# Expert stage of the feed-forward part: sorted token tiles handled two at a time, with one shared transpose and two half-height down projections

A Trainium2 kernel in raw Bass, reviewed for correctness before it was run.

## The reference

~~~python
import numpy as np
import jax
import jax.numpy as jnp
def _softmax(x, axis=-1):
    return jax.nn.softmax(x, axis=axis)
def _gelu(x):
    return jax.nn.gelu(x, approximate=True)
def _silu(x):
    return jax.nn.silu(x)
def _sigmoid(x):
    return jax.nn.sigmoid(x)
def _layernorm(x, axis=-1, eps=1e-05):
    m = jnp.mean(x, axis=axis, keepdims=True)
    v = jnp.var(x, axis=axis, keepdims=True)
    return (x - m) / jnp.sqrt(v + eps)
def _scatter_add(tgt, idx, src, axis=0):
    return tgt.at[idx].add(src)
def _segment_sum(src, seg, n):
    return jax.ops.segment_sum(src, seg, n)
kernel_name = 'mk_recurrent_d1_jaxref_r4_ee35cf'
def setup_inputs(seed: int=0):
    np.random.seed(seed)
    _w = jnp.asarray
    def _L0_attn_setup():
        import jax, jax.numpy as jnp
        import numpy as np
        N_HEADS = 16
        ROPE_BASE = 10000.0
        def _rope(x):
            B, L, H, Dh = x.shape
            half = Dh // 2
            inv_freq = 1.0 / ROPE_BASE ** (jnp.arange(0, half, dtype=jnp.float32) / half)
            ang = jnp.arange(L, dtype=jnp.float32)[:, None] * inv_freq[None, :]
            cos = jnp.concatenate([jnp.cos(ang), jnp.cos(ang)], axis=-1).astype(x.dtype)
            sin = jnp.concatenate([jnp.sin(ang), jnp.sin(ang)], axis=-1).astype(x.dtype)
            cos = cos[None, :, None, :]
            sin = sin[None, :, None, :]
            x1, x2 = (x[..., :half], x[..., half:])
            rot = jnp.concatenate([-x2, x1], axis=-1)
            return x * cos + rot * sin
        key = jax.random.key(seed)
        k1, k2, k3 = jax.random.split(key, 3)
        B, L, D = (2, 512, 256)
        x = jax.random.normal(k1, (B, L, D), dtype=jnp.float32)
        w_qkv = jax.random.normal(k2, (3 * D, D), dtype=jnp.float32) * D ** (-0.5)
        w_out = jax.random.normal(k3, (D, D), dtype=jnp.float32) * D ** (-0.5)
        return {'x': x, 'w_qkv': w_qkv, 'w_out': w_out}
    _L0_attn_in = _L0_attn_setup()
    def _L0_ffn_setup():
        import jax, jax.numpy as jnp
        import numpy as np
        B, S, H, E, D = (4, 1024, 256, 8, 64)
        key = jax.random.key(seed)
        k0, k1, k2, k3, k4 = jax.random.split(key, 5)
        scale_h = 1.0 / np.sqrt(H)
        scale_d = 1.0 / np.sqrt(D)
        return {'x': jax.random.normal(k0, (B, S, H), dtype=jnp.float32), 'gate_w': jax.random.normal(k1, (E, H), dtype=jnp.float32) * scale_h, 'wg': jax.random.normal(k2, (E, H, D), dtype=jnp.float32) * scale_h, 'wu': jax.random.normal(k3, (E, H, D), dtype=jnp.float32) * scale_h, 'wd': jax.random.normal(k4, (E, D, H), dtype=jnp.float32) * scale_d}
    _L0_ffn_in = _L0_ffn_setup()
    _d = {'L0_attn_x': _L0_attn_in['x'], 'L0_attn_w_qkv': _L0_attn_in['w_qkv'], 'L0_attn_w_out': _L0_attn_in['w_out'], 'L0_ffn_gate_w': _L0_ffn_in['gate_w'], 'L0_ffn_wg': _L0_ffn_in['wg'], 'L0_ffn_wu': _L0_ffn_in['wu'], 'L0_ffn_wd': _L0_ffn_in['wd']}
    _x0 = _d['L0_attn_x']
    _d['L0_attn_x'] = jax.random.normal(jax.random.fold_in(jax.random.key(seed), 1), (2, 2048, 256), dtype=_x0.dtype)
    del _x0
    return _d
def reference(L0_attn_x, L0_attn_w_qkv, L0_attn_w_out, L0_ffn_gate_w, L0_ffn_wg, L0_ffn_wu, L0_ffn_wd):
    def _L0_attn_ref(x, w_qkv, w_out):
        import jax, jax.numpy as jnp
        import numpy as np
        N_HEADS = 16
        ROPE_BASE = 10000.0
        def _rope(x):
            B, L, H, Dh = x.shape
            half = Dh // 2
            inv_freq = 1.0 / ROPE_BASE ** (jnp.arange(0, half, dtype=jnp.float32) / half)
            ang = jnp.arange(L, dtype=jnp.float32)[:, None] * inv_freq[None, :]
            cos = jnp.concatenate([jnp.cos(ang), jnp.cos(ang)], axis=-1).astype(x.dtype)
            sin = jnp.concatenate([jnp.sin(ang), jnp.sin(ang)], axis=-1).astype(x.dtype)
            cos = cos[None, :, None, :]
            sin = sin[None, :, None, :]
            x1, x2 = (x[..., :half], x[..., half:])
            rot = jnp.concatenate([-x2, x1], axis=-1)
            return x * cos + rot * sin
        B, L, D = x.shape
        H = N_HEADS
        Dh = D // H
        qkv = jnp.einsum('bld,ed->ble', x, w_qkv)
        q, k, v = jnp.split(qkv, 3, axis=-1)
        q = q.reshape(B, L, H, Dh)
        k = k.reshape(B, L, H, Dh)
        v = v.reshape(B, L, H, Dh)
        q = _rope(q)
        k = _rope(k)
        scale = 1.0 / jnp.sqrt(jnp.asarray(Dh, dtype=x.dtype))
        scores = jnp.einsum('blhd,bmhd->bhlm', q, k) * scale
        attn = jax.nn.softmax(scores, axis=-1)
        out = jnp.einsum('bhlm,bmhd->blhd', attn, v).reshape(B, L, D)
        return jnp.einsum('bld,ed->ble', out, w_out)
    def _L0_ffn_ref(x, gate_w, wg, wu, wd):
        import jax, jax.numpy as jnp
        import numpy as np
        B, S, H, E, D = (4, 1024, 256, 8, 64)
        b, s, h = x.shape
        xf = x.reshape(-1, h)
        logits = jnp.einsum('th,eh->te', xf, gate_w)
        expert_idx = jnp.argmax(logits, axis=-1)
        onehot = jax.nn.one_hot(expert_idx, gate_w.shape[0], dtype=x.dtype)
        g = jnp.einsum('th,ehd->etd', xf, wg)
        u = jnp.einsum('th,ehd->etd', xf, wu)
        inter = jnp.square(jax.nn.relu(g)) * u
        inter = inter * onehot.T[:, :, None]
        out = jnp.einsum('etd,edh->th', inter, wd)
        return out.reshape(b, s, h)
    x = L0_attn_x
    xn = _layernorm(x, axis=-1)
    s = _L0_attn_ref(xn, L0_attn_w_qkv, L0_attn_w_out)
    g = _silu(_L0_ffn_ref(xn, L0_ffn_gate_w, L0_ffn_wg, L0_ffn_wu, L0_ffn_wd))
    x = x + s * g
    return x
_drawn_inputs = setup_inputs
def setup_inputs(seed=0):
    import zlib
    import numpy as np
    out = dict(_drawn_inputs(seed))
    spreads = {}
    factors = {}
    for name, (base, spread) in spreads.items():
        noise = np.random.default_rng([zlib.crc32(name.encode()), seed]).standard_normal(out[name].shape)
        drawn = base * np.exp(spread * noise) if base else spread * noise
        out[name] = jnp.asarray(drawn.astype(out[name].dtype))
    for name, factor in factors.items():
        out[name] = (out[name] * factor).astype(out[name].dtype)
    return out
~~~

## The kernel before

This version passed the check below.

Parts that the change does not touch are left out, as marked.

~~~python
import concourse.bass as bass
from concourse import mybir
from contextlib import ExitStack
def layer_kernel(nc, x_in, w_in, wout_in, wg_in, wu_in, wd_in, rope_in, ident_in, rank_in, out):
    F32, BF16, F32R = mybir.dt.float32, mybir.dt.bfloat16, mybir.dt.float32r
    ALU, ACT, AX = mybir.AluOpType, mybir.ActivationFunctionType, mybir.AxisListType
    B, L, D = 2, 2048, 256
    H, DH = 16, 16
    E, DE = 8, 64
    P = 128
    NT = B * L // P
    GT = 4
    NG = NT // GT
    W = GT * P
    KC = D // P
    KB = L // P
    XCUT = (0, GT, 2 * GT, 4 * GT, NT)
    LAG = 2
    HB = KB // 2
    UNITS = {t: ((t - HB - 6, 0),) for t in range(HB + 6, 2 * HB + 6)}
    late = [(q, 1) for q in range(HB)] + [(q, u) for q in range(HB, KB) for u in range(2)]
    UNITS.update({NT + LAG - 12 + i: tuple(late[2 * i:2 * i + 2]) for i in range(12)})
    NU = 2 * KB
    NF = NT + E - 1
    ZR = 3
    FG = 3
    TB, EB, YB = 0, 1, 6
    XR = 3
    SC = 14
    FB = 3
    FP = 8
    NE = -(-NF // FP) * FP
    QK = 2 * D
    VG = D + E
    NPART = 2
    KR = 3 * DH
    KS = KR + NPART
    ABASE = 64
    HM = 2 * KC
    NM = NPART * HM
    NH = B * H
    QT = L // W
    SCALE = DH ** -0.5
    EPS = 1e-5
    NC = B * KC
    NR = 4
    CP = NH // 2 // NC
    LOADS = 6
    CUTS = 4
    NBB = 3
    SPIN = 4
    WARM = 20
    PVB = 3
    AB = 4
    AHEAD = KB + 5
    GROUPS = ((0, 1), (1, 2), (2, 4))
    GROUP_OF = (0, 1, 2, 2)
    ROUND = 2 * 4
# ... lines 59 to 61 left out
    with ctx:
        def sb(name, shape, dt=F32):
            return ctx.enter_context(nc.sbuf_tensor(name, shape, dt))
        def sem(name):
            return ctx.enter_context(nc.semaphore(name))
        parts_d = nc.dram_tensor("parts_d", (NPART, 2, B * D, L), F32, kind="Internal").ap()
        onum_d = nc.dram_tensor("onum_d", (B * D, L), F32, kind="Internal").ap()
        orec_d = nc.dram_tensor("orec_d", (NH, L), F32, kind="Internal").ap()
        xs_d = nc.dram_tensor("xs_d", (NF * P, D), F32, kind="Internal").ap()
        ys_d = nc.dram_tensor("ys_d", (NF * P, D), F32, kind="Internal").ap()
# ... lines 72 to 86 left out
        ARENA = 18800
# ... lines 88 to 112 left out
        GROUPS_END = at[0]
# ... lines 114 to 116 left out
        HEADS_AT = at[0]
        assert HEADS_AT >= GROUPS_END
        at[0] = 0
        wgu = cut([KC, E, 2 * DE])
        wd2 = cut([E, D])
        xs = [cut([FG, D]) for _ in range(XR)]
        xsT = [cut([KC, P]) for _ in range(2)]
        hr = [cut([DE]) for _ in range(2)]
        hu = [cut([DE]) for _ in range(2)]
        inter = [cut([P]) for _ in range(2)]
        interT = [cut([P]) for _ in range(2)]
        ysb = [cut([FG, D]) for _ in range(XR)]
        assert at[0] <= HEADS_AT
        at[0] = HEADS_AT
        most = [cut([KB, len(GROUPS)]) for _ in range(2)]
        most_early = most[0].rearrange("p t c -> p (t c)")[:, 0:2 * KB].rearrange("p (t u) -> p t u", u=2)
        best_m = cut([KB])
        mpart = cut([NPART * KB])
        mrow = cut([NPART * KB])
        spread = [cut([L // P]) for _ in range(2)]
        wo_sb = cut([KC, D])
        res_at = at[0]
        prob = [cut([L]) for _ in range(2)]
        prob += [x_sb[:, i * KB // 2:(i + 1) * KB // 2, :].rearrange("p t d -> p (t d)") for i in range(2)]
        pst = [prob[i].rearrange("p (m t) -> p m t", m=NM) for i in range(2)]
        after_prob, at[0] = at[0], res_at
        res = [cut([2, D]) for _ in range(NR)]
        assert at[0] <= after_prob
        at[0] = after_prob
        vst = [cut([KB, 32]) for _ in range(2)]
        osb = [cut([W]) for _ in range(2)]
        zeros_at = at[0]
        zeros = cut([ZR, D])
        after_zeros, at[0] = at[0], zeros_at
        hit = cut([NT, E])
# ... lines 152 to 168 left out
        ps = ctx.enter_context(nc.psum_tensor("ps", [P, 8, 512], F32))
# ... lines 170 to 199 left out
        counts_out = sem("counts_out")
        expert_ready = sem("expert_ready")
        rows_sorted = sem("rows_sorted")
        expert_weights = sem("expert_weights")
        pads_zeroed = sem("pads_zeroed")
        xs_loaded = [sem(f"xs_loaded{i}") for i in range(XR)]
        xs_turned = sem("xs_turned")
        xs_out = sem("xs_out")
        hid_done = sem("hid_done")
        relu_done = sem("relu_done")
        hu_ready = sem("hu_ready")
        inter_ready = sem("inter_ready")
        inter_turned = sem("inter_turned")
        inter_out = sem("inter_out")
        y_done = sem("y_done")
        y_out = sem("y_out")
        y_stored = [sem(f"y_stored{i}") for i in range(XR)]
        gate_ready = sem("gate_ready")
        first_ones = sem("first_ones")
        turn_ready = sem("turn_ready")
        table_set = sem("table_set")
        consts_ready = sem("consts_ready")
        a_loaded = [sem(f"a_loaded{i}") for i in range(2)]
        half_loaded = sem("half_loaded")
        e_scored = sem("e_scored")
        e_reduced = sem("e_reduced")
        a_scored = [sem(f"a_scored{i}") for i in range(len(GROUPS))]
# ... lines 227 to 249 left out
        PSTORES = 16 * NPART * 2
        NW = 2
        NP = NH // 2
        BENDS = (25,)
# ... lines 254 to 259 left out
        BANKS = banks_of_pair()
        PAIR_BUSES = [BANKS.count(i) for i in range(NBB)]
        NB2 = KB // 2
        ENDT = KB // 2
        SETUP_STEPS = 7 * (len(XCUT) - 1)
# ... lines 265 to 270 left out
        LAST_BANKS = [(4, 5, 6, 7, 0, 1, 2)[n % 7] for n in range(KB * QT)]
# ... lines 272 to 284 left out
        block = ctx.enter_context(nc.Block())
        def stack_loads(eng, head, qstack, kstack, base, done, cols=slice(0, L)):
            rows = bass.ds(head * DH, DH)
            for i, (q_part, k_part) in enumerate(((0, 0), (0, 1), (1, 0))):
                at = base + i * DH
                eng.dma_start(qstack[at:at + DH, cols], parts_d[q_part, 0, rows, cols]).then_inc(done, 16)
                eng.dma_start(kstack[at:at + DH, cols], parts_d[k_part, 1, rows, cols]).then_inc(done, 16)
        @block.sync
        def _(sp):
# ... lines 294 to 296 left out
            def clear_rows(i):
                sp.wait_ge(pads_zeroed, 1)
                sp.dma_start(xs_d[i * ZR * P:(i + 1) * ZR * P, :].rearrange("(p z) d -> p z d", z=ZR),
                             zeros).then_inc(rows_zeroed, 16)
            for p in range(NT // 2):
                b, t = divmod(p, KB // 2)
                sp.wait_ge(pt_out, 2 * p + 2)
                for m in range(NPART * 2):
                    a, qk = divmod(m, 2)
                    sp.dma_start(parts_d[a, qk, b * D:(b + 1) * D, t * 2 * P:(t + 1) * 2 * P].rearrange(
                        "(c p) t -> p c t", p=P),
                        pst[p % 2][:, m * KC:(m + 1) * KC, :]).then_inc(parts_stored[p % 2], 16)
                for i in range(2 * p, min(2 * p + 2, NF // ZR)):
                    clear_rows(i)
# ... lines 311 to 353 left out
            def load_head(head, s):
                rows, m = slice(P - 2 * DH, P - DH), NC - 1
                sp.wait_ge(o_stored[s], past(16 * QT * NP))
                sp.dma_start(onum[rows, m, :], onum_d[head * DH:(head + 1) * DH, :]).then_inc(chunk_loaded, 16)
                sp.wait_ge(rec_stored[s], past(16 * NP))
                src = orec_d[head:head + 1, :].unsqueeze(1).to_broadcast([1, DH, L])
                sp.dma_start(orec[rows, :], src).then_inc(chunk_loaded, 16)
            def load_chunk(m, p0, p1):
                rows = slice(p0 * 2 * DH, p1 * 2 * DH)
# ... lines 363 to 365 left out
                for s in range(2):
                    sp.wait_ge(o_stored[s], past(16 * QT * (m * CP + p1)))
                sp.dma_start(onum[rows, m, :], onum_d[m * P + rows.start:m * P + rows.stop, :]).then_inc(chunk_loaded, 16)
                for s in range(2):
                    sp.wait_ge(rec_stored[s], past(16 * (m * CP + p1)))
                src = orec_d[heads, :].unsqueeze(1).to_broadcast([(p1 - p0) * 2, DH, L])
                sp.dma_start(orec[rows, :], src).then_inc(chunk_loaded, 16)
            shift(0, 0)
            for i in range(2):
# ... lines 375 to 377 left out
            def load_sorted(g):
                if g >= XR:
                    sp.wait_ge(xs_turned, (g - XR + 1) * FG)
                sp.dma_start(xs[g % XR], xs_d[g * FG * P:(g + 1) * FG * P, :].rearrange(
                    "(z p) d -> p z d", p=P)).then_inc(xs_loaded[g % XR], 16)
            def store_sorted(g):
                sp.wait_ge(y_out, (g + 1) * FG)
                sp.dma_start(ys_d[g * FG * P:(g + 1) * FG * P, :].rearrange("(z p) d -> p z d", p=P),
                             ysb[g % XR]).then_inc(y_stored[g % XR], 16)
            def load_experts():
                sp.wait_ge(won_ready, 1)
                for k in range(KC):
                    for i, src in enumerate((wg_in, wu_in)):
                        sp.dma_start(wgu[:, k, :, i * DE:(i + 1) * DE],
                                     src[:, k, :].rearrange("p (e f) -> p e f", f=DE)).then_inc(expert_weights, 16)
                for i in range(2):
                    sp.dma_start(wd2[0:DE, :, :].rearrange("p (c i) d -> p c i d", i=2)[:, :, i, :],
                                 wd_in[i * DE:(i + 1) * DE, :, :]).then_inc(expert_weights, 16)
            def experts():
                for g in range(NF // FG):
                    if g + XR < NF // FG:
                        load_sorted(g + XR)
                    store_sorted(g)
            def pair(pi, between=None):
                for s in range(2):
                    n = pi * 2 + s
                    known = isinstance(n, int)
                    if not known or n + 1 < NH:
                        shift(n + 1, 1 - s)
                    if not known or n + 3 < NH:
# ... lines 408 to 432 left out
            for m in range(NC):
# ... lines 434 to 436 left out
                if m == 0:
                    for i in range(XR):
                        sp.wait_ge(y_stored[i], 16 * len(range(i, NF // FG, XR)))
                if not peeled:
                    load_chunk(m, 0, CP)
# ... lines 442 to 448 left out
        def _(act):
            act.dma_start(ident[:], ident_in).then_inc(ident_loaded, 16)
            act.dma_start(w_sb, w_in).then_inc(first_loaded, 16)
            for dst, src in ((rope, rope_in), (rank[:], rank_in)):
# ... lines 453 to 458 left out
            def normal(t):
# ... lines 460 to 463 left out
                if t % GT == GT - 1:
                    ins.then_inc(xn_ready, 1)
            act.wait_ge(counters_set, 1)
            act.wait_ge(table_set, 1)
            nc.scalar.activation(table_in[:, 1:2], table_in[:, 0:1], ACT.Sqrt, scale=0.0)
            root(0)
            def xt_copy(n, i):
# ... lines 471 to 473 left out
                nc.scalar.copy(xnT[n % 2][:, :, i * 2 * P:(i + 1) * 2 * P],
                               ps[:, 4, :].rearrange("p (k t) -> p k t", k=KC)).then_inc(xt_out, 1)
            def qkv_copy(t):
                o = 2 * (t % 2)
# ... lines 478 to 514 left out
            def sums_out(s, pi):
                act.wait_ge(pv_done[1], past(pi * KB + (s + 1) * NB2))
                act.wait_ge(spread_in[s], past(pi * 16))
                act.wait_ge(o_stored[s], past(pi * (16 * QT)))
                nc.scalar.copy(osb[s], ps[:, PVB, :]).then_inc(o_out[s], 1)
            def turned_out(i):
                act.wait_ge(xs_turned, i + 1)
                if i >= 2:
                    act.wait_ge(hid_done, i - 1)
                nc.scalar.copy(xsT[i % 2], ps[:, TB, 0:D].rearrange("p (k t) -> p k t", k=KC)).then_inc(xs_out, 1)
            def experts():
                nc.scalar.activation(table_in[:, 1:2], table_in[:, 0:1], ACT.Silu)
                turned_out(0)
                sums_out(1, FB - 1)
                for i in range(NF + 2):
                    if i + 1 < NF:
                        turned_out(i + 1)
                    if i < NF:
                        act.wait_ge(hid_done, i + 1)
                        if i >= 2:
                            act.wait_ge(inter_ready, i - 1)
                        nc.scalar.activation(hr[i % 2], ps[:, EB + i % 2, 0:DE], ACT.Relu).then_inc(relu_done, 1)
                    if i >= 2:
                        act.wait_ge(y_done, i - 1)
                        g, z = divmod(i - 2, FG)
                        if g >= XR and z == 0:
                            act.wait_ge(y_stored[g % XR], g // XR * 16)
                        nc.scalar.activation(ysb[g % XR][:, z, :], ps[:, YB + i % 2, 0:D], ACT.Silu).then_inc(y_out, 1)
            def exps(pi, s, first):
                for kb in range(KB):
                    slots = 2 if last_head(pi, s) and kb >= 2 else len(prob)
                    if not (isinstance(pi, int) and pi * 2 * KB + s * KB + kb < slots):
                        act.wait_ge(pv_done[kb % 2], past(pi * KB + (s * NB2 + kb // 2 + 1 - slots // 2)))
                    for c in range(QT):
                        bank = b_bank(pi, s, kb, c)
                        act.wait_ge(scored[bank], b_before(pi, s, kb, c) + 1)
                        nc.scalar.activation(prob_of(pi, s, kb)[:, c * W:(c + 1) * W], ps[:, bank, :], ACT.Exp,
                                             scale=SCALE).then_inc(exp_done[bank], 1)
                        if isinstance(pi, int) and pi == 0 and s == 0 and kb == 0 and c == 2:
                            act.wait_ge(counts_done, 1)
                            nc.scalar.copy(counts, ps[:, PVB, 0:2 * E]).then_inc(counts_out, 1)
                        if kb == 1 and c == (2 if last_head(pi, s) else 1) and not first:
                            sums_out(1 - s, pi - 1 + s)
            exps(0, 0, True)
            exps(0, 1, False)
            for pi in range(1, FB):
# ... lines 561 to 577 left out
        def _(dve):
            base, count = [0], [0]
            def link(ins, wait=True):
                count[0] += 1
                ins.then_inc(dve_step, 1)
                if wait:
                    dve.wait_ge(dve_step, base[0] + count[0])
# ... lines 585 to 606 left out
            for k in range(2):
# ... lines 608 to 611 left out
                if k == 0:
                    for j in range(GT):
                        ins = nc.vector.tensor_scalar(gate[:, j, :], x_sb[:, j, :], mean[:, j:j + 1], rstd[:, j:j + 1],
                                                      ALU.subtract, ALU.mult)
                    ins.then_inc(xn_ready, 1)
            dve.wait_ge(x_loaded[2], 16)
            statistics(XCUT[2], XCUT[3])
# ... lines 619 to 701 left out
            routed = [0]
            def route(ins):
                routed[0] += 1
                ins.then_inc(route_step, 1)
                dve.wait_ge(route_step, routed[0])
            def choose():
                full = [P, NT, E]
                dve.wait_ge(rows_zeroed, 16 * (NF // ZR))
                route(nc.vector.tensor_reduce(best_l, logits, AX.X, ALU.max))
                route(nc.vector.tensor_tensor(hit, logits, best_l.unsqueeze(2).to_broadcast(full), ALU.is_equal))
                route(nc.vector.tensor_tensor(hit, hit, rank[:].unsqueeze(1).to_broadcast(full), ALU.mult))
                route(nc.vector.tensor_reduce(best_l, hit, AX.X, ALU.max))
                nc.vector.tensor_tensor(won, hit, best_l.unsqueeze(2).to_broadcast(full), ALU.is_equal).then_inc(won_ready, 1)
            def experts_of_tiles(k):
                end = ends[(E.bit_length() - 1) % 2][:, E:2 * E - 1]
# ... lines 717 to 727 left out
                elif k == 4:
                    nc.vector.tensor_copy(expert, packed_f).then_inc(expert_ready, 1)
            base[0], count[0] = SETUP_STEPS, 0
            for k in range(CUTS):
# ... lines 732 to 748 left out
                    invert(1 - s, pi + s)
                for u in range(len(GROUPS)):
                    if not last_pair or (s == 0 and ahead < KB):
                        reduce(g + AHEAD, (s + 1 + ahead // KB) % 2, ahead % KB, u)
                    k = 2 * (ahead - KB) + u // 2 + 1
                    if u != 1 and 0 <= k < CUTS and coming:
                        cut_maxima(k, pi * 2 + (s + 1), 1 - s, s, (pi + 1) * 64)
            def pair(pi, last_pair):
                for s in range(2):
                    for kb in range(KB):
                        step(pi, last_pair, s, kb)
            def experts():
                for i in range(NF + 1):
                    if i < NF:
                        dve.wait_ge(relu_done, i + 1)
                        nc.vector.tensor_tensor(hu[i % 2], hr[i % 2], ps[:, EB + i % 2, DE:2 * DE], ALU.mult).then_inc(hu_ready, 1)
                        dve.wait_ge(hu_ready, i + 1)
                        if i == 0:
                            dve.wait_ge(pads_zeroed, 3)
                        if i >= 2:
                            dve.wait_ge(inter_turned, i - 1)
                        nc.vector.tensor_tensor(inter[i % 2][:, 0:DE], hu[i % 2], hr[i % 2],
                                                ALU.mult).then_inc(inter_ready, 1)
                    if i >= 1:
                        dve.wait_ge(inter_turned, i)
                        if i >= 3:
                            dve.wait_ge(y_done, i - 2)
                        nc.vector.tensor_copy(interT[(i - 1) % 2], ps[:, PVB, 0:P]).then_inc(inter_out, 1)
            for pi in range(FB):
                base[0], count[0] = pi * (2 * (CUTS - 1)) + (SETUP_STEPS + CUTS - 1), 0
                pair(pi, False)
                assert count[0] == 2 * (CUTS - 1)
            experts()
            with dve.Fori(FB, NP - 1) as pi:
                base[0], count[0] = pi * (2 * (CUTS - 1)) + (SETUP_STEPS + CUTS - 1), 0
                pair(pi, False)
                assert count[0] == 2 * (CUTS - 1)
            base[0], count[0] = (NP - 1) * (2 * (CUTS - 1)) + (SETUP_STEPS + CUTS - 1), 0
            pair(NP - 1, True)
            base[0], count[0] = base[0] + count[0], 0
            dve.wait_ge(sums_spread, 1)
# ... lines 790 to 806 left out
        def _(pool):
            for counter in from_one:
                pool.sem_inc(counter, 1)
            pool.sem_inc(counters_set, 1)
            def step(ins):
                done[0] += 1
                ins.then_inc(pool_step, 1)
                pool.wait_ge(pool_step, done[0])
            done = [0]
            TT = nc.gpsimd.tensor_tensor
            nc.gpsimd.memset(zeros, 0.0).then_inc(pads_zeroed, 1)
            step(nc.gpsimd.memset(ones_b[:], 1.0))
            step(nc.gpsimd.affine_select(before_b[:], ones_b[:], [[1, P]], ALU.is_gt, 0.0, base=0, channel_multiplier=-1))
# ... lines 820 to 824 left out
            for s in range(2):
                ins = nc.gpsimd.memset(vst[s], 1.0)
            ins.then_inc(consts_ready, 1)
            pool.wait_ge(consts_ready, 1)
            pool.wait_ge(weights_loaded, 16 * NW)
            hd = DH // 2
            for lo, src in ((0, 0), (hd, 0), (2 * hd, hd), (3 * hd, 2 * hd)):
                nc.gpsimd.tensor_copy(turn[:, :, lo:lo + hd], rope[:, :, src:src + hd]).then_inc(turn_ready, 1)
            pool.wait_ge(ident_loaded, 16)
            nc.gpsimd.tensor_copy(sum_rows[:].rearrange("p (c i) -> p c i", i=32),
                                  ident[:, 0:P:32].unsqueeze(2).to_broadcast([P, QT, 32])).then_inc(sum_rows_ready, 1)
            pool.wait_ge(turn_ready, 4)
            pool.wait_ge(sum_rows_ready, 1)
            for i in range(2):
                for lo in (32, ABASE + 32):
                    nc.gpsimd.memset(ks[i][lo:lo + 32, :], -1.0).then_inc(first_ones, 1)
            pool.wait_ge(first_ones, 4)
            def add_turned(t):
# ... lines 843 to 851 left out
            def route():
# ... lines 853 to 861 left out
                so_far = held[i]
                nc.gpsimd.tensor_copy(own_b, so_far[:, KB + NT - 1, :]).then_inc(own_ready, 1)
                return so_far
            def assign():
# ... lines 866 to 879 left out
            def place(so_far):
# ... lines 881 to 888 left out
                step(nc.gpsimd.tensor_copy(pos, pos_f))
                pool.wait_ge(rows_zeroed, 16 * (NF // ZR))
                pool.wait_ge(xn_ready, NG)
            def scatter(lo, hi):
                for t in range(lo, hi):
                    if t:
                        pool.wait_ge(rows_sorted, 16 * t)
                    nc.gpsimd.indirect_dma_start(xs_d, bass.IndirectOffsetOnAxis(ap=pos[:, t:t + 1], axis=0),
                                                 gate[:, t, :], None).then_inc(rows_sorted, 16)
            def collect(lo, hi):
                if lo == 0:
                    for i in range(XR):
                        pool.wait_ge(y_stored[i], 16 * len(range(i, NF // FG, XR)))
                    pool.wait_ge(rows_sorted, 16 * NT)
                for t in range(lo, hi):
                    if t:
                        pool.wait_ge(gate_ready, 16 * t)
                    nc.gpsimd.indirect_dma_start(gate[:, t, :], None, ys_d,
                                                 bass.IndirectOffsetOnAxis(ap=pos[:, t:t + 1], axis=0)).then_inc(gate_ready, 16)
            def stage(b, j, s, pi):
                pool.wait_ge(o_out[s], past(pi))
                h = j * 2 + s
                pool.wait_ge(consts_ready, 1)
                nc.gpsimd.tensor_copy(vst[s][:, :, 1:1 + DH],
                                      v_sb[:, b * KB:(b + 1) * KB, bass.ds(h * DH, DH)]).then_inc(v_staged[s], 1)
            def weigh(m):
                pool.wait_ge(chunk_loaded, 16 * 2 * (m + 1))
                nc.gpsimd.tensor_tensor(onum[:, m, :], onum[:, m, :], orec, ALU.mult).then_inc(chunk_weighed, 1)
            for s in range(2):
                stage(0, 0, s, 0)
            so_far = route()
            place(so_far)
            scatter(0, SC)
            stage(0, 1, 0, 1)
            scatter(SC, 2 * SC)
            stage(0, 1, 1, 1)
            scatter(2 * SC, NT)
            pool.wait_ge(v_staged[1], 2)
            pool.wait_ge(pt_done, NT)
            pool.wait_ge(pt_out, NT)
            nc.gpsimd.memset(wd2[DE:P, :, :], 0.0).then_inc(pads_zeroed, 1)
            pool.wait_ge(pads_zeroed, 2)
            for i in range(2):
                ins = nc.gpsimd.memset(inter[i][:, DE:P], 0.0)
            ins.then_inc(pads_zeroed, 1)
            pool.wait_ge(pads_zeroed, 3)
            for pi in range(2, FB):
                for s in range(2):
                    stage(0, pi, s, pi)
            for s in range(2):
                stage(0, FB, s, FB)
            collect(0, SC)
            stage(0, FB + 1, 0, FB + 1)
            collect(SC, 2 * SC)
            stage(0, FB + 1, 1, FB + 1)
            collect(2 * SC, NT)
            for m in range(1, NC):
                b, first = divmod(m * CP, H // 2)
                skip = max(0, FB + 2 - m * CP)
                with pool.Fori(first + skip, first + CP) as j:
                    for s in range(2):
                        stage(b, j, s, j + b * (H // 2))
                weigh(m - 1)
            pool.wait_ge(chunk_loaded, 16 * 2 * (NC + 1))
            nc.gpsimd.tensor_tensor(onum[0:P - DH, NC - 1, :], onum[0:P - DH, NC - 1, :], orec[0:P - DH, :],
                                    ALU.mult).then_inc(chunk_weighed, 1)
        @block.tensor
        def _(pe):
            pe.wait_ge(counters_set, 1)
# ... lines 958 to 961 left out
            def turn_x(n, i):
# ... lines 963 to 965 left out
                for j in range(2 * i, 2 * i + 2):
                    for k in range(KC):
                        last = nc.tensor.transpose(ps[:, 4, (2 * k + j % 2) * P:(2 * k + j % 2 + 1) * P],
                                                   gate[:, n * GT + j, k * P:(k + 1) * P], ident[:])
                last.then_inc(xt_done, 1)
            def qkv(t, k):
                n, j = divmod(t, GT)
# ... lines 973 to 981 left out
                if k == KC - 1:
                    last.then_inc(qkv_done, 1)
            def turn_q(t):
                pe.wait_ge(rope_done, 2 * (t + 1))
                if t:
                    pe.wait_ge(pt_out, t)
                for q in range(HM):
                    last = nc.tensor.transpose(ps[:, 5, q * P:(q + 1) * P], rq[t % 2][:, q * P:(q + 1) * P], ident[:])
                last.then_inc(pt_done, 1)
            def score_early(n, t, u):
                if n:
# ... lines 993 to 998 left out
                for h, base in enumerate((ABASE, 0)):
                    last = nc.tensor.matmul(ps[:, 6 + h, :], qs[0][base:base + KR, t * P:(t + 1) * P].bitcast(F32R),
                                            ks[0][base:base + KR, (2 * u + h) * W:(2 * u + h + 1) * W].bitcast(F32R),
                                            start=True, stop=True)
                last.then_inc(e_scored, 1)
            def spin(n, bank):
                for _ in range(n):
# ... lines 1006 to 1034 left out
            def score_a(t, head_slot, tile, c):
# ... lines 1036 to 1040 left out
                if c == GROUPS[u][1] - 1:
                    ins.then_inc(a_scored[u], 1)
            def score(pi, s, kb, c):
                bank = b_bank(pi, s, kb, c)
# ... lines 1045 to 1048 left out
                nc.tensor.matmul(ps[:, bank, :], ks[s][at:at + KS, kb * P:(kb + 1) * P].bitcast(F32R),
                                 qs[s][at:at + KS, c * W:(c + 1) * W].bitcast(F32R), start=True, stop=True).then_inc(scored[bank], 1)
            def weigh_values(n, lo, hi):
                pi, in_pair = divmod(n, 2 * KB)
# ... lines 1053 to 1063 left out
                if hi == W:
                    last.then_inc(pv_done[kb % 2], 1)
            def weigh_behind(p, first):
                place, step = p % ROUND, first + (p - first * QT) // ROUND * 2 - 2
# ... lines 1068 to 1093 left out
            nc.tensor.matmul(ps[:, PVB, 0:E], before_b[:], own_b, start=True, stop=True)
            nc.tensor.matmul(ps[:, PVB, E:2 * E], ones_b[:], own_b, start=True, stop=True).then_inc(counts_done, 1)
            pe.wait_ge(counts_out, 1)
            score(0, 0, 0, QT - 1)
            def pair(pi, last_pair, hold=False):
                for s in range(2):
                    for kb in range(KB):
# ... lines 1101 to 1113 left out
                        for c in range(QT):
# ... lines 1115 to 1129 left out
                            else:
                                weigh_behind((g + 1) * QT + c, first)
            def turn_sorted(i):
                g, z = divmod(i, FG)
                if z == 0:
                    pe.wait_ge(xs_loaded[g % XR], (g // XR + 1) * 16)
                if i:
                    pe.wait_ge(xs_out, i)
                for k in range(KC):
                    last = nc.tensor.transpose(ps[:, TB, k * P:(k + 1) * P], xs[g % XR][:, z, k * P:(k + 1) * P], ident[:])
                last.then_inc(xs_turned, 1)
            which, packed = {}, {}
            def expert_of(i):
                g, z = divmod(i, FP)
                if z == 0:
                    packed[g] = pe.value_load(expert[0:1, g:g + 1], min_val=0, max_val=E ** FP - 1)
                which[i] = pe.snap(packed[g] // E ** z % E, min_val=0, max_val=E - 1)
            def open_experts():
                for c in range(QT):
                    pe.wait_ge(exp_done[b_bank(FB - 1, 1, KB - 1, c)], past(b_before(FB - 1, 1, KB - 1, c) + 1))
                pe.wait_ge(expert_ready, 1)
                expert_of(0)
                turn_sorted(0)
            def experts():
                pe.wait_ge(expert_weights, 16 * 6)
                pe.wait_ge(pads_zeroed, 3)
                for i in range(NF + 2):
                    if i + 1 < NF:
                        turn_sorted(i + 1)
                    if i < NF:
                        pe.wait_ge(xs_out, i + 1)
                        if i >= 2:
                            pe.wait_ge(relu_done, i - 1)
                            pe.wait_ge(hu_ready, i - 1)
                        for k in range(KC):
                            last = nc.tensor.matmul(ps[:, EB + i % 2, 0:2 * DE], xsT[i % 2][:, k, :],
                                                    wgu[:, k, bass.ds(which[i], 1), :], start=(k == 0), stop=(k == KC - 1))
                        last.then_inc(hid_done, 1)
                    if 1 <= i <= NF:
                        if i == 1:
                            pe.wait_ge(o_out[1], past(FB))
                        pe.wait_ge(inter_ready, i)
                        if i >= 2:
                            pe.wait_ge(inter_out, i - 1)
                        nc.tensor.transpose(ps[:, PVB, 0:P], inter[(i - 1) % 2], ident[:]).then_inc(inter_turned, 1)
                    if i >= 2:
                        if i == 2:
                            pe.wait_ge(a_reduced[GROUP_OF[YB - AB]], past(FB * 2 * KB + AHEAD - KB))
                        pe.wait_ge(inter_out, i - 1)
                        if i >= 4:
                            pe.wait_ge(y_out, i - 3)
                        nc.tensor.matmul(ps[:, YB + i % 2, 0:D], interT[(i - 2) % 2], wd2[:, bass.ds(which.pop(i - 2), 1), :],
                                         start=True, stop=True).then_inc(y_done, 1)
                    if i + 1 < NF:
                        expert_of(i + 1)
                pe.wait_ge(inter_out, NF)
                spin(1, PVB)
                pe.wait_ge(loaded[0], (FB + 1) * (16 * LOADS))
                pe.wait_ge(shift_loaded[0], (FB + 1) * 64)
                pe.wait_ge(xs_out, NF)
                pe.wait_ge(hu_ready, NF)
                for c in range(QT - 1):
                    score(FB, 0, 0, c)
                for c in range(QT):
                    if c == 2:
                        pe.wait_ge(y_out, NF)
                    score_a(FB * (2 * KB) + AHEAD, 1, AHEAD - KB, c)
                spin(3, PVB)
            for pi in range(FB):
                pair(pi, False, hold=(pi == FB - 1))
# ... lines 1200 to 1204 left out
            for b in range(B):
                for i in range(ENDT):
# ... lines 1207 to 1209 left out
                    if i == 0:
                        pe.wait_ge(chunk_weighed, KC * (b + 1))
                    if b == B - 1 and i == 0:
                        pe.wait_ge(last_stored, 16 * QT)
                    if n == 1:
                        pe.wait_ge(o_out[1], past(NP))
                        pe.wait_ge(sum_rows_ready, 1)
                        pe.wait_ge(exp_done[AB], past(LAST_BANKS.count(AB)))
                        nc.tensor.matmul(ps[:, AB, :], sum_rows[:], osb[1], start=True, stop=True).then_inc(sums_spread, 1)
                    if n == PVB:
                        pe.wait_ge(o_out[1], past(NP))
                    if n >= 4:
                        pe.wait_ge(res_ready[n % 4], n // 4)
                    for t in range(2):
                        for k in range(KC):
                            last = nc.tensor.matmul(ps[:, i % 4, t * D:(t + 1) * D],
                                                    onum[:, b * KC + k, (2 * i + t) * P:(2 * i + t + 1) * P], wo_sb[:, k, :],
                                                    start=(k == 0), stop=(k == KC - 1))
                    last.then_inc(proj_done, 1)
def kernel(L0_attn_x, L0_attn_w_qkv, L0_attn_w_out, L0_ffn_gate_w, L0_ffn_wg, L0_ffn_wu, L0_ffn_wd):
    import numpy as np
    import concourse.bacc as bacc
    from concourse import mybir
    from concourse.bass_utils import run_bass_kernel_spmd
    def rows(a):
        return np.ascontiguousarray(a.reshape(-1, 128, a.shape[-1]).transpose(1, 0, 2))
    x = np.ascontiguousarray(L0_attn_x)
# ... lines 1237 to 1241 left out
    arrays = {
# ... lines 1243 to 1248 left out
        "rope": np.tile(rows(table), (1, x.shape[0], 1)),
        "ident": np.eye(128, dtype=np.float32),
        "rank": np.tile(np.arange(e, 0, -1, dtype=np.float32), (128, 1)),
# ... lines 1252 to 1254 left out
    for name, a in arrays.items():
        feed[f"in_{name}"] = a
        args.append(nc.dram_tensor(f"in_{name}", a.shape, mybir.dt.from_np(a.dtype), kind="ExternalInput").ap())
    args.append(nc.dram_tensor("out", x.shape, mybir.dt.float32, kind="ExternalOutput").ap())
# ... lines 1259 to 1262 left out
~~~

## The change

Each expert tile has a hidden width of only 64, so the earlier code padded it with zeros to 128 before the transpose and the down projection. This version puts two consecutive tiles side by side in one 128-column `inter`, so one transpose and one PSUM copy serve both. The even tile's down projection contracts partitions 0 to 63 against `wd2`. The odd tile's contracts partitions 64 to 127 against weights that GpSimd copies for it into `down_up`, a view of the rotary table `turn`, which is idle by then.

~~~diff
--- before.py
+++ after.py
@@ -29,8 +29,9 @@
     SC = 14
     FB = 3
     FP = 8
     NE = -(-NF // FP) * FP
+    NF2 = -(-NF // 2)
     QK = 2 * D
     VG = D + E
     NPART = 2
     KR = 3 * DH
@@ -135,8 +136,9 @@
         mrow = cut([NPART * KB])
         spread = [cut([L // P]) for _ in range(2)]
         wo_sb = cut([KC, D])
         res_at = at[0]
+        down_up = [turn[:, i * 8:(i + 1) * 8, :].rearrange("p t w -> p (t w)") for i in range(2)]
         prob = [cut([L]) for _ in range(2)]
         prob += [x_sb[:, i * KB // 2:(i + 1) * KB // 2, :].rearrange("p t d -> p (t d)") for i in range(2)]
         pst = [prob[i].rearrange("p (m t) -> p m t", m=NM) for i in range(2)]
         after_prob, at[0] = at[0], res_at
@@ -210,8 +212,9 @@
         hu_ready = sem("hu_ready")
         inter_ready = sem("inter_ready")
         inter_turned = sem("inter_turned")
         inter_out = sem("inter_out")
+        down_staged = sem("down_staged")
         y_done = sem("y_done")
         y_out = sem("y_out")
         y_stored = [sem(f"y_stored{i}") for i in range(XR)]
         gate_ready = sem("gate_ready")
@@ -389,11 +392,12 @@
                 for k in range(KC):
                     for i, src in enumerate((wg_in, wu_in)):
                         sp.dma_start(wgu[:, k, :, i * DE:(i + 1) * DE],
                                      src[:, k, :].rearrange("p (e f) -> p e f", f=DE)).then_inc(expert_weights, 16)
-                for i in range(2):
-                    sp.dma_start(wd2[0:DE, :, :].rearrange("p (c i) d -> p c i d", i=2)[:, :, i, :],
-                                 wd_in[i * DE:(i + 1) * DE, :, :]).then_inc(expert_weights, 16)
+                for half in range(2):
+                    for i in range(2):
+                        rows = wd2[half * DE:(half + 1) * DE, :, :].rearrange("p (c i) d -> p c i d", i=2)
+                        sp.dma_start(rows[:, :, i, :], wd_in[i * DE:(i + 1) * DE, :, :]).then_inc(expert_weights, 16)
             def experts():
                 for g in range(NF // FG):
                     if g + XR < NF // FG:
                         load_sorted(g + XR)
@@ -525,22 +529,24 @@
             def experts():
                 nc.scalar.activation(table_in[:, 1:2], table_in[:, 0:1], ACT.Silu)
                 turned_out(0)
                 sums_out(1, FB - 1)
-                for i in range(NF + 2):
-                    if i + 1 < NF:
-                        turned_out(i + 1)
-                    if i < NF:
-                        act.wait_ge(hid_done, i + 1)
-                        if i >= 2:
-                            act.wait_ge(inter_ready, i - 1)
-                        nc.scalar.activation(hr[i % 2], ps[:, EB + i % 2, 0:DE], ACT.Relu).then_inc(relu_done, 1)
-                    if i >= 2:
-                        act.wait_ge(y_done, i - 1)
-                        g, z = divmod(i - 2, FG)
-                        if g >= XR and z == 0:
-                            act.wait_ge(y_stored[g % XR], g // XR * 16)
-                        nc.scalar.activation(ysb[g % XR][:, z, :], ps[:, YB + i % 2, 0:D], ACT.Silu).then_inc(y_out, 1)
+                for j in range(NF2 + 2):
+                    for i in (2 * j, 2 * j + 1):
+                        if i + 1 < NF:
+                            turned_out(i + 1)
+                        if i < NF:
+                            act.wait_ge(hid_done, i + 1)
+                            if i >= 2:
+                                act.wait_ge(inter_ready, i - 1)
+                            nc.scalar.activation(hr[i % 2], ps[:, EB + i % 2, 0:DE], ACT.Relu).then_inc(relu_done, 1)
+                    for i in (2 * j - 4, 2 * j - 3):
+                        if 0 <= i < NF:
+                            act.wait_ge(y_done, i + 1)
+                            g, z = divmod(i, FG)
+                            if g >= XR and z == 0:
+                                act.wait_ge(y_stored[g % XR], g // XR * 16)
+                            nc.scalar.activation(ysb[g % XR][:, z, :], ps[:, YB + i % 2, 0:D], ACT.Silu).then_inc(y_out, 1)
             def exps(pi, s, first):
                 for kb in range(KB):
                     slots = 2 if last_head(pi, s) and kb >= 2 else len(prob)
                     if not (isinstance(pi, int) and pi * 2 * KB + s * KB + kb < slots):
@@ -757,24 +763,24 @@
                 for s in range(2):
                     for kb in range(KB):
                         step(pi, last_pair, s, kb)
             def experts():
-                for i in range(NF + 1):
-                    if i < NF:
+                for j in range(NF2 + 1):
+                    for i in (2 * j, 2 * j + 1):
+                        if i >= NF:
+                            continue
                         dve.wait_ge(relu_done, i + 1)
                         nc.vector.tensor_tensor(hu[i % 2], hr[i % 2], ps[:, EB + i % 2, DE:2 * DE], ALU.mult).then_inc(hu_ready, 1)
                         dve.wait_ge(hu_ready, i + 1)
-                        if i == 0:
-                            dve.wait_ge(pads_zeroed, 3)
-                        if i >= 2:
-                            dve.wait_ge(inter_turned, i - 1)
-                        nc.vector.tensor_tensor(inter[i % 2][:, 0:DE], hu[i % 2], hr[i % 2],
+                        if j >= 2:
+                            dve.wait_ge(inter_turned, j - 1)
+                        nc.vector.tensor_tensor(inter[j % 2][:, i % 2 * DE:(i % 2 + 1) * DE], hu[i % 2], hr[i % 2],
                                                 ALU.mult).then_inc(inter_ready, 1)
-                    if i >= 1:
-                        dve.wait_ge(inter_turned, i)
-                        if i >= 3:
-                            dve.wait_ge(y_done, i - 2)
-                        nc.vector.tensor_copy(interT[(i - 1) % 2], ps[:, PVB, 0:P]).then_inc(inter_out, 1)
+                    if j >= 1:
+                        dve.wait_ge(inter_turned, j)
+                        if j >= 3:
+                            dve.wait_ge(y_done, 2 * (j - 2))
+                        nc.vector.tensor_copy(interT[(j - 1) % 2], ps[:, PVB, 0:P]).then_inc(inter_out, 1)
             for pi in range(FB):
                 base[0], count[0] = pi * (2 * (CUTS - 1)) + (SETUP_STEPS + CUTS - 1), 0
                 pair(pi, False)
                 assert count[0] == 2 * (CUTS - 1)
@@ -910,8 +916,20 @@
                 h = j * 2 + s
                 pool.wait_ge(consts_ready, 1)
                 nc.gpsimd.tensor_copy(vst[s][:, :, 1:1 + DH],
                                       v_sb[:, b * KB:(b + 1) * KB, bass.ds(h * DH, DH)]).then_inc(v_staged[s], 1)
+            def stage_down():
+                pool.wait_ge(expert_ready, 1)
+                pool.wait_ge(expert_weights, 16 * 8)
+                for i in range(1, NF, 2):
+                    g, z = divmod(i, FP)
+                    if z == 1:
+                        packed = pool.value_load(expert[0:1, g:g + 1], min_val=0, max_val=E ** FP - 1)
+                    which = pool.snap(packed // E ** z % E, min_val=0, max_val=E - 1)
+                    if i >= 4:
+                        pool.wait_ge(y_done, i - 3)
+                    nc.gpsimd.tensor_copy(down_up[i // 2 % 2][DE:P, :].unsqueeze(1),
+                                          wd2[DE:P, bass.ds(which, 1), :]).then_inc(down_staged, 1)
             def weigh(m):
                 pool.wait_ge(chunk_loaded, 16 * 2 * (m + 1))
                 nc.gpsimd.tensor_tensor(onum[:, m, :], onum[:, m, :], orec, ALU.mult).then_inc(chunk_weighed, 1)
             for s in range(2):
@@ -925,19 +943,14 @@
             scatter(2 * SC, NT)
             pool.wait_ge(v_staged[1], 2)
             pool.wait_ge(pt_done, NT)
             pool.wait_ge(pt_out, NT)
-            nc.gpsimd.memset(wd2[DE:P, :, :], 0.0).then_inc(pads_zeroed, 1)
-            pool.wait_ge(pads_zeroed, 2)
-            for i in range(2):
-                ins = nc.gpsimd.memset(inter[i][:, DE:P], 0.0)
-            ins.then_inc(pads_zeroed, 1)
-            pool.wait_ge(pads_zeroed, 3)
             for pi in range(2, FB):
                 for s in range(2):
                     stage(0, pi, s, pi)
             for s in range(2):
                 stage(0, FB, s, FB)
+            stage_down()
             collect(0, SC)
             stage(0, FB + 1, 0, FB + 1)
             collect(SC, 2 * SC)
             stage(0, FB + 1, 1, FB + 1)
@@ -1150,40 +1163,49 @@
                 pe.wait_ge(expert_ready, 1)
                 expert_of(0)
                 turn_sorted(0)
             def experts():
-                pe.wait_ge(expert_weights, 16 * 6)
-                pe.wait_ge(pads_zeroed, 3)
-                for i in range(NF + 2):
-                    if i + 1 < NF:
-                        turn_sorted(i + 1)
-                    if i < NF:
-                        pe.wait_ge(xs_out, i + 1)
-                        if i >= 2:
-                            pe.wait_ge(relu_done, i - 1)
-                            pe.wait_ge(hu_ready, i - 1)
-                        for k in range(KC):
-                            last = nc.tensor.matmul(ps[:, EB + i % 2, 0:2 * DE], xsT[i % 2][:, k, :],
-                                                    wgu[:, k, bass.ds(which[i], 1), :], start=(k == 0), stop=(k == KC - 1))
-                        last.then_inc(hid_done, 1)
-                    if 1 <= i <= NF:
-                        if i == 1:
+                pe.wait_ge(expert_weights, 16 * 8)
+                for j in range(NF2 + 2):
+                    for i in (2 * j, 2 * j + 1):
+                        if i + 1 < NF:
+                            turn_sorted(i + 1)
+                        if i < NF:
+                            pe.wait_ge(xs_out, i + 1)
+                            if i >= 2:
+                                pe.wait_ge(relu_done, i - 1)
+                                pe.wait_ge(hu_ready, i - 1)
+                            for k in range(KC):
+                                last = nc.tensor.matmul(ps[:, EB + i % 2, 0:2 * DE], xsT[i % 2][:, k, :],
+                                                        wgu[:, k, bass.ds(which[i], 1), :], start=(k == 0), stop=(k == KC - 1))
+                            last.then_inc(hid_done, 1)
+                        if i + 1 < NF:
+                            expert_of(i + 1)
+                    if 1 <= j <= NF2:
+                        if j == 1:
                             pe.wait_ge(o_out[1], past(FB))
-                        pe.wait_ge(inter_ready, i)
-                        if i >= 2:
-                            pe.wait_ge(inter_out, i - 1)
-                        nc.tensor.transpose(ps[:, PVB, 0:P], inter[(i - 1) % 2], ident[:]).then_inc(inter_turned, 1)
-                    if i >= 2:
-                        if i == 2:
+                        pe.wait_ge(inter_ready, min(2 * j, NF))
+                        if j >= 2:
+                            pe.wait_ge(inter_out, j - 1)
+                        nc.tensor.transpose(ps[:, PVB, 0:P], inter[(j - 1) % 2], ident[:]).then_inc(inter_turned, 1)
+                    if j >= 2:
+                        if j == 2:
                             pe.wait_ge(a_reduced[GROUP_OF[YB - AB]], past(FB * 2 * KB + AHEAD - KB))
-                        pe.wait_ge(inter_out, i - 1)
-                        if i >= 4:
-                            pe.wait_ge(y_out, i - 3)
-                        nc.tensor.matmul(ps[:, YB + i % 2, 0:D], interT[(i - 2) % 2], wd2[:, bass.ds(which.pop(i - 2), 1), :],
-                                         start=True, stop=True).then_inc(y_done, 1)
-                    if i + 1 < NF:
-                        expert_of(i + 1)
-                pe.wait_ge(inter_out, NF)
+                        else:
+                            pe.wait_ge(y_out, 2 * (j - 2))
+                        pe.wait_ge(inter_out, j - 1)
+                        for i in (2 * j - 4, 2 * j - 3):
+                            if i >= NF:
+                                continue
+                            if i % 2:
+                                pe.wait_ge(down_staged, i // 2 + 1)
+                                rows, weights = slice(DE, P), down_up[i // 2 % 2][DE:P, :]
+                            else:
+                                rows, weights = slice(0, DE), wd2[0:DE, bass.ds(which[i], 1), :]
+                            which.pop(i)
+                            nc.tensor.matmul(ps[:, YB + i % 2, 0:D], interT[j % 2][rows, :], weights,
+                                             start=True, stop=True).then_inc(y_done, 1)
+                pe.wait_ge(inter_out, NF2)
                 spin(1, PVB)
                 pe.wait_ge(loaded[0], (FB + 1) * (16 * LOADS))
                 pe.wait_ge(shift_loaded[0], (FB + 1) * 64)
                 pe.wait_ge(xs_out, NF)
~~~

## The check

The check is the build for the chip, then a run in the instruction-level simulator with its race detector on. The run must end, and the outputs must be finite and agree with the reference within bounds. The ways it can end:

A. it passes
B. a data race: two accesses to the same memory (SBUF, PSUM or DRAM) that nothing orders, a PSUM bank conflict among them
C. a semaphore race: a wait that different increments can meet, or an increment or clear that is not ordered with a wait and can change what the wait sees
D. deadlock or hang: instructions wait on each other for ever, whether the build finds the cycle, the simulator stops, or the run times out
E. NaN or inf turns up in an output or on the way
F. wrong values: finite, but they differ from the reference by more than the check allows
G. a read of memory that was never written or still holds another tile's data, or an access out of bounds
H. the build refuses the kernel: no space, an operand or instruction that the hardware rules do not allow, or a check of the builder such as low-precision accumulation
I. the chip stops the program with an error

## The review, before the run

Numbers used: NF = 39, NF2 = 20, FG = XR = 3. The last pair holds only tile 38.

**Weights.** `load_experts` now issues 4 + 4 DMAs. PE and GpSimd both wait for `16 * 8`, the full total. `wd_in[i * DE:(i + 1) * DE]` holds experts 2c+i, and both halves of `wd2` receive the same layout. The upper half was a GpSimd memset and is now a DMA issued beside the lower-half load. That load already covered the same columns safely.

**`down_up`.** GpSimd writes slot `i // 2 % 2`. Tile i reuses the slot of tile i-4, and `pool.wait_ge(y_done, i - 3)` is exactly that tile's completion. PE waits `down_staged >= i // 2 + 1`. There are 19 odd tiles, so 19 increments. `packed` reloads at z == 1, that is i = 1, 9, 17, 25, 33, which is correct. Earlier readers of `turn` finish before `pt_done` reaches NT, and GpSimd still waits for that. Each view is 8 × 32 = 256 columns, equal to D.

**`inter`.** DVE iteration j writes the two halves of `inter[j % 2]`. The slot's last reader is the transpose of pair j-2, covered by `inter_turned >= j - 1`. PE transposes pair j-1 after `inter_ready >= min(2 * j, NF)`, so both halves are written. For the last pair the upper half still holds tile 35. It is finite, and its product is never used. No zero padding is needed, so dropping the `pads_zeroed` waits is sound. The remaining wait for 1 is still met by `memset(zeros, 0.0)`.

**`interT` and bank PVB.** DVE copies pair j-1 after `inter_turned >= j`. The slot was last read by pair j-3, whose second tile brings `y_done` to 2(j-2), the value waited for. PE reads `interT[j % 2]` for pair j-2, which has the same parity. The next transpose waits `inter_out >= j - 1`. Copies total 20, matching `pe.wait_ge(inter_out, NF2)`.

**Banks 6 and 7.** Tiles 2j-4 and 2j-3 overwrite results of tiles up to 2j-5, and `y_out >= 2 * (j - 2)` covers both. At j == 2 the `a_reduced` wait covers both banks, since they are in the same group. Among the down projections, row groups 0–63 and 64–127 never share a bank.

**`hr`, `hu`, `xsT`, banks 1 and 2.** Waits remain per tile. Reuse of `hu` is ordered through ACT: `inter_ready >= i - 1` comes before relu i, which comes before DVE writes `hu`.

**Deadlock.** PE iteration j needs from DVE and ACT only iteration j-1 results, plus ACT's `turned_out(2j+1)`, which those permit. ACT needs y of pair j-2, issued in PE iteration j. SP loads group G after `y_out >= 3G - 9`. The latest turn in iteration j is tile 2j+2, which needs at most 2j-7, while 2j-4 are guaranteed. GpSimd enters `stage_down` after `o_out[1]`, which ACT produces before its loop. It formerly sat in `collect` waiting for all of `y_stored`, so nothing new is delayed.

**Final trips.** ACT and PE run j = 0..21, and tile 38 is handled at j = 21. `y_out` ends at 39 as SP and `wait_ge(y_out, NF)` expect. Later reuse of the arena waits on `y_stored`, which follows every `down_staged` wait.

**Operands.** Stationary and moving operands both start at partition 64 with 64 rows. Partition 64 is already used by `qs[0][base:base + KR]`. The dictionary `which` holds seven entries on PE at peak, up from three.

**Least trust.** The allocation of `turn` is not shown. If it lay in the arena below `HEADS_AT`, `down_up` would almost certainly fall on expert buffers, which fill 9984 words from offset 0, and a race would follow. Its use as a dedicated idle buffer suggests a separate tensor. Second is GpSimd's register-offset read starting at partition 64.

A 81%, B 6%, C 1%, D 3%, E 1%, F 3%, G 1%, H 4%, I 0%.

Forecast: A.

## The result

The version failed with a data race.

~~~text
RaceCondition: Serialization hazard (Pool instruction with Q7 core 4 reading SBUF partitions 64-79 then Pool instruction with Q7 core 0 reading SBUF partitions 64-79): the earlier instruction is Pool instruction #159 and engine Pool is only synchronized with Pool instructions through #157 when the current instruction issues; two Q7 cores both reading, or both writing, the same 16 SBUF partitions at the same time can corrupt data and hang the Pool engine (seen on trn2 hardware). Make the Pool engine wait for the earlier instruction's completion before it issues the current one.
Earlier instruction:
I-6062 :  PL TensorCopy wait:S[consts_ready]>=1 out=[dt.float32@arena_set+15569:[[18800, 128], [32, 16], [1, 16]]] in=[dt.float32@v_sb_set+112:[[8192, 128], [256, 16], [1, 16]]]  update:S[v_staged1]++1
Current instruction:
I-6074 :  PL TensorCopy out=[dt.float32@turn_set+65536:[[1024, 64], [1, 256]]] in=[dt.float32@arena_set:R[Pool_tmp_6085][[18800, 64], [1, 256]]]  update:S[down_staged]++1
~~~

## The repair

A later version passed the same check. Against the failing version:

~~~diff
--- before.py
+++ after.py
@@ -914,25 +914,28 @@
             def stage(b, j, s, pi):
                 pool.wait_ge(o_out[s], past(pi))
                 h = j * 2 + s
                 pool.wait_ge(consts_ready, 1)
                 nc.gpsimd.tensor_copy(vst[s][:, :, 1:1 + DH],
                                       v_sb[:, b * KB:(b + 1) * KB, bass.ds(h * DH, DH)]).then_inc(v_staged[s], 1)
             def stage_down():
                 pool.wait_ge(expert_ready, 1)
                 pool.wait_ge(expert_weights, 16 * 8)
+                pool.wait_ge(v_staged[1], FB + 1)
                 for i in range(1, NF, 2):
                     g, z = divmod(i, FP)
                     if z == 1:
                         packed = pool.value_load(expert[0:1, g:g + 1], min_val=0, max_val=E ** FP - 1)
                     which = pool.snap(packed // E ** z % E, min_val=0, max_val=E - 1)
                     if i >= 4:
                         pool.wait_ge(y_done, i - 3)
+                    if i > 1:
+                        pool.wait_ge(down_staged, i // 2)
                     nc.gpsimd.tensor_copy(down_up[i // 2 % 2][DE:P, :].unsqueeze(1),
                                           wd2[DE:P, bass.ds(which, 1), :]).then_inc(down_staged, 1)
             def weigh(m):
                 pool.wait_ge(chunk_loaded, 16 * 2 * (m + 1))
                 nc.gpsimd.tensor_tensor(onum[:, m, :], onum[:, m, :], orec, ALU.mult).then_inc(chunk_weighed, 1)
             for s in range(2):
                 stage(0, 0, s, 0)
             so_far = route()
             place(so_far)
~~~

## Which parts matter

Each of these was run through the same check:

- only the part of the repair at lines 923 to 923 (from `for i in range(1, NF, 2):`) of the failing version: passed the check
- only the part of the repair at lines 930 to 930 (from `nc.gpsimd.tensor_copy(down_up[i // 2 % 2][DE:P, :].unsqueeze(1),`) of the failing version: failed with a data race, as before

## Why

The fault lies between two GpSimd instructions. The last staging copy before `stage_down()` and the first copy inside it both read partitions 64–79 of SBUF, through different Q7 cores, and nothing makes Pool wait for the first to complete before it issues the second.

The earlier instruction in the message can be identified by counting. It reads `v_sb_set+112`, and 112 / 16 gives head 7. It updates `v_staged1`, so s = 1, and `h = j * 2 + s` gives j = 3 = FB. It is the s = 1 call of `stage(0, FB, s, FB)`, the line just above `stage_down()`. It covers 128 partitions from partition 0, and the tool puts its core 4 on partitions 64–79.

The current instruction writes `turn_set+65536` with a row of 1024, so it starts at partition 64 in slot 0 of `down_up`. It covers 64 partitions, and the tool puts its core 0 on partitions 64–79. By the tool's account, a Pool instruction that starts at partition 64 is thus dealt out from core 0. Slot 0 fits i = 1. As Pool's knowledge of completed work only grows, the first copy is also where an unordered pair would show first.

Between the two stand these lines:

- `pool.wait_ge(expert_ready, 1)` and `pool.wait_ge(expert_weights, 16 * 8)`. One follows a DVE copy and the other follows DMAs, and the message shows that neither brings the completion of the staging copy with it.
- `if i >= 4: pool.wait_ge(y_done, i - 3)`, which does not apply to i = 1.

The `o_out[s]` wait in `stage` stands before the staging copy, so it cannot cover it. Hence Pool is "only synchronized with Pool instructions through #157" while the staging copy is #159. Program order on Pool does not close this gap, because a core that has finished its share may start the next instruction. The page "GPSIMD Engine Reference" of the Trainium skill says that consecutive Pool instructions are not a barrier between the cores.

The old code shows the guard. Its Pool memset of `wd2[DE:P, :, :]`, also starting at partition 64, came after `pool.wait_ge(v_staged[1], 2)`, and `pool.wait_ge(pads_zeroed, 2)` stood between it and the full-height memsets of `inter` that followed. The change left the first wait where it was. It removed the memsets and placed the new partition-64 copies after four further staging copies, with no renewed wait.

The line of the repair that removes the fault is `pool.wait_ge(v_staged[1], FB + 1)`. Slot 1 is staged for pairs 0, 1, 2 and 3, so the fourth increment, FB + 1 = 4, belongs to the copy in the message. Waiting for it means that all its cores have finished. Each core works in order, so the s = 0 copy before it is finished too. With this line alone the check passed. It is a cure: it adds the completion wait that the message asks for.

The other line, `pool.wait_ge(down_staged, i // 2)`, does not remove the fault. Alone it left the same race. It orders one down copy after the previous one. Both start at partition 64 and split over the cores in the same way, and the check passes without it.

On the way out of `stage_down`, the next staging copy follows `collect(0, SC)`. That waits for every `y_stored`, which follows all of `y_done` and so PE's waits on `down_staged`.

The evidence does not name instruction #157. It also does not show whether the write side of the same pair would have been reported, or which values the failing version would have produced.

## On a chip

It can, if the two copies overlap in time, which nothing printed here shows: the tool message says that two Q7 cores reading, or both writing, the same 16 partitions at once can corrupt data and hang the Pool engine, and that this was seen on trn2 hardware. The page "GPSIMD Engine Reference" of the Trainium skill supports that the cores are not held together between Pool instructions, but its measured case is a stale read after a write, not two reads. No chip run of this kernel is shown.

## The review in hindsight

The review forecast A and gave B 6%, tied to where `turn` might lie. The step that went wrong is the `down_up` paragraph. It ordered GpSimd's writes against PE's reads and against earlier readers of `turn`, but never set the new copy against the Pool instruction just before it. Pool was treated as ordered with itself.

A second step was right in its conclusion, since the repaired version drops the same waits, but it passed over the clue: "No zero padding is needed, so dropping the `pads_zeroed` waits is sound." That checks the waits only for the zeros they announced. Two of them were Pool waiting on Pool, one of these right after the memset that started at partition 64, and `pool.wait_ge(v_staged[1], 2)` before that memset also counts Pool's own copies. Asking why Pool waited for its own staging copies before touching `wd2[DE:P, :, :]`, and why that wait stayed at 2 when the partition-64 work moved behind `stage(0, FB, s, FB)`, would have shown the missing count of 4.

The review did list "GpSimd's register-offset read starting at partition 64" as the second least trusted place, but did not tie it to ordering. How an instruction that starts at partition 64 is dealt to the cores is spelled out only by the tool message, so the exact pair was harder to see than the missing wait.

Its other counts are not contradicted: with the one wait added, the check passed.

## What to carry to other kernels

When Pool work is moved, take its Pool-on-Pool waits along and count them again at the new place. Before deleting a wait together with the work it announced, ask what else it ordered.
